# A change to a kernel

A Trainium2 kernel in raw Bass. Each change is traced through the code before it is run; then its result is given, and at the end why.

## The inputs

From the reference program:

~~~python
kernel_name = 'mk_early_fusion_embed_d1_tok_img1024_r4_407cf3'
~~~

The reference program's inputs, by name, type and shape:

~~~text
x: float32 [8, 1, 256, 256]
x_txt: int32 [8, 128]
L0_tok_vector_field: float32 [256, 256, 2]
L0_tok_nabla_w: float32 [2, 1, 3, 3]
L0_tok_div_w: float32 [1, 2, 3, 3]
L0_txt_emb: float32 [8000, 256]
L0_txt_Wq: float32 [4, 256, 256]
L0_txt_Wk: float32 [4, 256, 256]
L0_txt_Wv: float32 [4, 256, 256]
L0_txt_Wc: float32 [4, 256, 256]
L0_txt_W1: float32 [4, 256, 1024]
L0_txt_b1: float32 [4, 1024]
L0_txt_W2: float32 [4, 1024, 256]
L0_txt_b2: float32 [4, 256]
L0_txt_g1: float32 [4, 256]
L0_txt_be1: float32 [4, 256]
L0_txt_g2: float32 [4, 256]
L0_txt_be2: float32 [4, 256]
L0_attn_sink_bias: float32 []
L0_attn_Wq: float32 [256, 256]
L0_attn_bq: float32 [256]
L0_attn_Wk: float32 [64, 256]
L0_attn_bk: float32 [64]
L0_attn_Wv: float32 [64, 256]
L0_attn_bv: float32 [64]
L0_attn_Wo: float32 [256, 256]
L0_attn_bo: float32 [256]
L0_ffn_W_fc: float32 [1024, 256]
L0_ffn_W_proj: float32 [256, 1024]
~~~

## The kernel

This version passes the check below. Parts that the changes do not touch are left out, as marked.

~~~python
from contextlib import ExitStack
import concourse.bass as bass
from concourse import mybir
F32 = mybir.dt.float32
BF16 = mybir.dt.bfloat16
I32 = mybir.dt.int32
U32 = mybir.dt.uint32
ALU = mybir.AluOpType
ACT = mybir.ActivationFunctionType
AX = mybir.AxisListType
P = 128
B, IMG = 8, 256
D, KC = 256, 2
SEQ = 128
VOCAB = 8000
LAYERS, TH, TKD, M = 4, 16, 16, 1024
MC = M // P
TOK = IMG + SEQ
TT = TOK // P
WIN, FH, FKV, HD = 64, 8, 2, 32
EPS = 1e-5
ITERS = 10
PAIRS = B // 2
RPP = IMG // 64
SLOTS = 2 * ITERS
HALF = 8
MASKED = -65536.0
STEPS = 5
SCALE_T = float(TKD) ** -0.5
SCALE_F = float(HD) ** -0.5
ORDER = [("A", 0), ("A", 1), ("F", 0), ("A", 2), ("F", 1), ("A", 3), ("F", 2), ("F", 3)]
SLOTS_IN = {"A": 3, "F": 2}
def build(nc, d, out):
    with ExitStack() as ctx:
        def sb(name, shape, dt=F32):
            return ctx.enter_context(nc.sbuf_tensor(name, shape, dt))
        def ps(name, shape, dt=F32):
            return ctx.enter_context(nc.psum_tensor(name, shape, dt))
        def sem(name):
            return ctx.enter_context(nc.semaphore(name))
        filtered = nc.dram_tensor("filtered", (2, B, IMG, IMG), F32, kind="Internal").ap()
        ident = sb("ident", [P, P])
        ident_h = sb("ident_h", [P, P], BF16)
# ... lines 44 to 47 left out
        mask = sb("mask", [P, 2, 4, P], BF16)
        head_mask = sb("head_mask", [P, HALF])
        ones_pad = sb("ones_pad", [P, 2, 2 * TKD])
        pow_half = sb("pow_half", [P, 4])
        row_mask = sb("row_mask", [P, 4])
        bq_m = sb("bq_m", [P, KC, 4])
# ... lines 54 to 63 left out
        tok_idx = sb("tok_idx", [P, B], U32)
        h = sb("h", [P, B, D])
        w_attn = sb("w_attn", [P, KC, 4 * D])
        w1 = sb("w1", [P, KC, M])
        w2 = sb("w2", [P, MC, D])
        vecs = sb("vecs", [P, 5, D])
# ... lines 70 to 85 left out
        o_all = sb("o_all", [P, PAIRS, RPP, IMG])
# ... lines 87 to 92 left out
        p0 = sb("p0", [P, RPP, IMG + 1])
# ... lines 94 to 100 left out
        bq_f = sb("bq_f", [P, KC])
# ... lines 102 to 111 left out
        xnT = sb("xnT", [P, KC, WIN + TOK])
        kT_f = sb("kT_f", [P, FKV, WIN + TOK])
# ... lines 114 to 128 left out
        def ringed(t):
            return t[:, 0:4 * (IMG + 2)].rearrange("p (r c) -> p r c", r=4)
# ... lines 131 to 144 left out
        quad = [s_flat[0][:, 0:512], s_flat[0][:, 512:1024], s_flat[1][:, 0:512], s_flat[1][:, 512:1024]]
        sums = [ps_m, quad[0]]
        t_flat = ps_t[:, :, :].rearrange("p a n -> p (a n)")
        t_heads = t_flat.rearrange("p (h k) -> p h k", h=HALF)
        halo_flat = halo[:, :, :].rearrange("p a n -> p (a n)")
        names = [
            "l_vec", "l_attn", "l_w1", "l_w2", "l_bc", "l_tok", "l_img", "l_fus", "st_img", "st_out", "g_emb",
            "l_taps",
            "c_pool", "c_scaled", "c_idx", "c_general",
            "pe_hT", "pe_q", "pe_k", "pe_v", "pe_s", "pe_pT", "pe_o", "pe_wc", "pe_ff1", "pe_ff2",
            "act_hT", "act_q", "act_k", "act_v", "act_exp", "act_pT", "act_ff1",
            "dve_max", "dve_attn", "dve_wc", "dve_ln1", "dve_ff2", "h_ready", "dve_stat", "pool_rstd", "pool_eps",
            "pe_halo", "act_tanh", "act_img", "dve_flux", "dve_div",
# ... lines 158 to 167 left out
        @block.sync
        def _(sp):
            sp.dma_start(taps[:, 0:18], d["nabla_w"].partition_broadcast(P)).then_inc(s["l_taps"], 16)
            sp.dma_start(taps[:, 18:36], d["div_w"].partition_broadcast(P)).then_inc(s["l_taps"], 16)
            sp.dma_start(tokens[:], d["tokens"]).then_inc(s["l_tok"], 16)
            sp.dma_start(pe[:], d["pe"]).then_inc(s["l_tok"], 16)
            for img in range(2):
                for comp in range(2):
                    sp.dma_start(vf[64 * img:64 * img + 64, comp], d["vf"][comp].rearrange("(p r) c -> p r c", r=RPP)).then_inc(s["l_img"], 16)
            for pair in range(PAIRS):
                sp.dma_start(o_all[:, pair], d["o"][2 * pair:2 * pair + 2].rearrange("b (p r) c -> (b p) r c", r=RPP)).then_inc(s["l_img"], 16)
            sp.dma_start(w_attn[:], d["w_attn"][0]).then_inc(s["l_attn"], 16)
            sp.dma_start(b1[:], d["b1"][0]).then_inc(s["l_bc"], 16)
            sp.dma_start(vecs[:], d["vecs"][0].partition_broadcast(P)).then_inc(s["l_vec"], 16)
            sp.dma_start(w1[:], d["w1"][0]).then_inc(s["l_w1"], 16)
            sp.dma_start(w2[:], d["w2"][0]).then_inc(s["l_w2"], 16)
            for t, n in ((wq_f, "wq_f"), (wk_f, "wk_f"), (wv_f, "wv_f"), (wo_f, "wo_f"), (w_fc, "w_fc"), (w_pr, "w_pr"), (bq_f, "bq_f"), (bk_f, "bk_f")):
                sp.dma_start(t[:], d[n]).then_inc(s["l_fus"], 16)
            for t, n in ((bv_f, "bv_f"), (bo_f, "bo_f"), (sink, "sink")):
                sp.dma_start(t[:], d[n].partition_broadcast(P)).then_inc(s["l_fus"], 16)
            sp.wait_ge(s["c_general"], 1)
            which = sp.value_load(general[0:1, 0:1], min_val=0, max_val=1)
            with sp.If(which > 0):
                for k in range(2):
                    sp.dma_start(gen_vf[k], d["vf"][k].rearrange("(p r) c -> p r c", r=2)).then_inc(s["gen_vf_in"], 16)
                def ring_rows(t, done):
                    sp.dma_start(t[1:P, 0], t[0:P - 1, 2]).then_inc(done, 16)
                    sp.dma_start(t[0:P - 1, 3], t[1:P, 1]).then_inc(done, 16)
                with sp.Fori(0, B) as b:
                    sp.wait_ge(s["gen_free"], b + 1)
                    sp.dma_start(gen_o, d["o"][bass.ds(b, 1)].rearrange("b (p r) c -> p (b r) c", r=2)).then_inc(s["gen_o_in"], 16)
                    with sp.Fori(0, ITERS) as it:
                        sp.wait_ge(s["gen_u_done"], (ITERS + 1) * b + it + 2)
# ... lines 201 to 204 left out
                    sp.wait_ge(s["gen_out"], b + 1)
                    sp.dma_start(filtered[1][bass.ds(b, 1)].rearrange("b (p r) c -> p (b r) c", r=2), gen_w).then_inc(s["gen_st"], 16)
                sp.wait_ge(s["gen_st"], 16 * B)
            def store_pair(l):
                sp.wait_ge(s["act_img"], l + 1)
                dst = filtered[0].rearrange("(a b) (p r) c -> a (b p) r c", b=2, r=RPP)
                dst = dst[l] if isinstance(l, int) else dst[bass.ds(l, 1)].rearrange("a p r c -> p (a r) c")
                sp.dma_start(dst, f_out[:]).then_inc(s["st_img"], 16)
            with sp.Fori(0, LAYERS - 1) as l:
                sp.wait_ge(s["pe_wc"], 4 * l + 4)
                sp.dma_start(w_attn[:], d["w_attn"][bass.ds(l + 1, 1)].rearrange("a p c n -> p (a c) n")).then_inc(s["l_attn"], 16)
                sp.wait_ge(s["pe_ff1"], 16 * l + 16)
                sp.dma_start(w1[:], d["w1"][bass.ds(l + 1, 1)].rearrange("a p c n -> p (a c) n")).then_inc(s["l_w1"], 16)
                sp.wait_ge(s["pe_ff2"], 4 * l + 4)
                sp.dma_start(w2[:], d["w2"][bass.ds(l + 1, 1)].rearrange("a p c n -> p (a c) n")).then_inc(s["l_w2"], 16)
                sp.wait_ge(s["h_ready"], 4 * l + 8)
                sp.dma_start(vecs[:], d["vecs"][bass.ds(l + 1, 1)].partition_broadcast(P).rearrange("p a v n -> p (a v) n")).then_inc(s["l_vec"], 16)
                sp.wait_ge(s["act_ff1"], 16 * l + 16)
                sp.dma_start(b1[:], d["b1"][bass.ds(l + 1, 1)].rearrange("a p m -> p (a m)")).then_inc(s["l_bc"], 16)
                store_pair(l)
            store_pair(LAYERS - 1)
            sp.wait_ge(s["st_img"], 16 * PAIRS + 16)
            out_v = out.rearrange("b (t p) n -> b p t n", p=P)
            def load_x(b, j):
                src = filtered[bass.ds(which, 1), bass.ds(b, 1)].rearrange("w b (t p) c -> p (w b t) c", p=P)
                sp.dma_start(x[:, j, 0:2], src).then_inc(l_x[j], 16)
            def store(b, j):
                sp.wait_ge(s["f_out"], b + 3)
                sp.dma_start(out_v[bass.ds(b, 1)].rearrange("b p t n -> p (b t) n"), res[:, j]).then_inc(s["st_out"], 16)
            for j in range(2):
                load_x(j, j)
            with sp.Fori(0, B // 2 - 1) as g:
                for j in range(2):
                    sp.wait_ge(s["f_y"], 2 * g + j + 2)
                    load_x(2 * g + 2 + j, j)
                for j in range(2):
                    store(2 * g + j, j)
            for j in range(2):
                store(B - 2 + j, j)
            sp.wait_ge(s["st_out"], 16 * B + 16)
        @block.gpsimd
        def _(pool):
            c = 0
            def const(ins):
                nonlocal c
                ins.then_inc(s["c_pool"], 1)
                c += 1
                pool.wait_ge(s["c_pool"], c)
            const(pool.memset(ones[:], 1.0))
            const(pool.memset(mask[:], 0.0))
            const(pool.affine_select(out=ident[:], in_=ones[:, 0:P], compare_op=ALU.is_equal, fill=0.0, base=0, pattern=[[-1, P]], channel_multiplier=1))
            const(pool.tensor_copy(ident_h[:], ident[:]))
            const(pool.affine_select(out=up_shift[:], in_=ones[:, 0:P], compare_op=ALU.is_equal, fill=0.0, base=-1, pattern=[[-1, P]], channel_multiplier=1))
            const(pool.affine_select(out=down_shift[:], in_=ones[:, 0:P], compare_op=ALU.is_equal, fill=0.0, base=1, pattern=[[-1, P]], channel_multiplier=1))
            const(pool.memset(up_shift[:, 63:64], 0.0))
            const(pool.memset(down_shift[:, 64:65], 0.0))
            const(pool.memset(edge[:], 0.0))
            const(pool.memset(edge[:, 63:64], -1.0))
            const(pool.memset(edge[:, 127:128], -1.0))
            const(pool.memset(pow_half[:], -0.5))
            const(pool.memset(eps_c[:], EPS))
            for first in range(2):
                for half in range(2):
                    m = mask[64 * half:64 * half + 64, first]
                    const(pool.affine_select(out=m, in_=m, compare_op=ALU.is_gt, fill=MASKED, base=0, pattern=[[0, 4], [1, P]], channel_multiplier=-1))
                    const(pool.affine_select(out=m, in_=m, compare_op=ALU.is_ge, fill=MASKED, base=WIN, pattern=[[0, 4], [-1, P]], channel_multiplier=1))
                    if first and half == 0:
                        const(pool.affine_select(out=m, in_=m, compare_op=ALU.is_ge, fill=MASKED, base=-WIN, pattern=[[0, 4], [1, P]], channel_multiplier=0))
            const(pool.memset(v_f[:, :, :, HD:], 1.0))
            const(pool.memset(v[:], 0.0))
            const(pool.memset(ones_pad[:], 0.0))
            for o in range(2):
                const(pool.memset(ones_pad[:, o, TKD * o:TKD * o + TKD], 1.0))
            for t in (xnT[:, :, 0:WIN], kT_f[:, :, 0:WIN], p0[:, :, 0:1]):
                const(pool.memset(t, 0.0))
            const(pool.memset(u[:, :, IMG:], -1.0))
            pool.wait_ge(s["c_idx"], 1)
            for b in range(B):
                pool.indirect_dma_start(h[:, b, :], None, d["emb"], bass.IndirectOffsetOnAxis(ap=tok_idx[:, b:b + 1], axis=0)).then_inc(s["g_emb"], 16)
            with pool.Fori(0, 2 * LAYERS * PAIRS) as n:
                pool.wait_ge(s["dve_stat"], n + 1)
                pool.tensor_tensor(var_eps[:, 0:2], mv[:, 0:2, 1], eps_c[:, 0:2], ALU.add).then_inc(s["pool_eps"], 1)
                pool.wait_ge(s["pool_eps"], n + 1)
                pool.tensor_tensor(rstd[:, 0:2], var_eps[:, 0:2], pow_half[:, 0:2], ALU.pow).then_inc(s["pool_rstd"], 1)
            with pool.Fori(0, 2 * B) as n:
                pool.wait_ge(s["f_stat"], n + 1)
                pool.tensor_tensor(var_eps[:], mv[:, :, 1], eps_c[:, 0:TT], ALU.add).then_inc(s["f_eps"], 1)
                pool.wait_ge(s["f_eps"], n + 1)
                pool.tensor_tensor(rstd[:], var_eps[:], pow_half[:, 0:TT], ALU.pow).then_inc(s["f_rstd"], 1)
        N_CONST = 13 + 9 + 5 + 3 + 1
        @block.tensor
        def _(pe_):
            mm, tr = pe_.matmul, pe_.transpose
            def filter_slot(l, k):
                if k % 2 == 0:
                    pe_.wait_ge(s["act_tanh"], ITERS * l + k // 2 + 1)
                    mm(halo[:, 0], up_shift[:], u[:, 0, 0:IMG], start=True, stop=False)
                    mm(halo[:, 0], edge[:], ones[0:1, 0:IMG], start=False, stop=True).then_inc(s["pe_halo"], 1)
                else:
                    pe_.wait_ge(s["dve_flux"], ITERS * l + k // 2 + 1)
                    mm(halo[:, 1], down_shift[:], p1[:, RPP - 1], start=True, stop=True).then_inc(s["pe_halo"], 1)
            def turn_h(l, place, bank):
                what, i = ORDER[place]
                pe_.wait_ge(s["h_ready"] if what == "A" else s["dve_ln1"], 4 * l + i + 1)
                for t in range(2):
                    for c in range(KC):
                        last = tr(bank[:, D * c + P * t:D * c + P * t + P], h[:, 2 * i + t, P * c:P * c + P], ident[:])
                last.then_inc(s["pe_hT"], 1)
            def scores(l, i, n):
                t, g = n // 2, n % 2
                if n == 0:
                    pe_.wait_ge(s["act_q"], 4 * l + i + 1)
                if n == 1:
                    pe_.wait_ge(s["act_v"], 4 * l + i + 1)
                if n < 2:
                    pe_.wait_ge(s["act_k"], 8 * l + 2 * i + g + 1)
                for half in range(2):
                    last = mm(ps_s[g][:, 4 * half:4 * half + 4].rearrange("p h k -> p (h k)"), qT[:, g, P * t:P * t + P],
                              km[:, g, t, 4 * half:4 * half + 4].rearrange("p h k -> p (h k)"), start=True, stop=True)
                last.then_inc(s["pe_s"], 1)
            def turn_probs(l, i, n, done):
                pe_.wait_ge(s["act_exp"], 16 * l + 4 * i + n + 1)
                if n == 0:
                    pe_.wait_ge(s["dve_ff2"], 4 * l + done + 1)
                    pe_.wait_ge(s["dve_wc"], 4 * l + i + 1)
                for hh in range(HALF):
                    last = tr(t_heads[:, hh], prob[:, n % 2, hh], ident[:])
                last.then_inc(s["pe_pT"], 1)
            def attend(l, i, n):
                t, g = n // 2, n % 2
                pe_.wait_ge(s["act_pT"], 16 * l + 4 * i + n + 1)
                for den in range(2):
                    for o in range(2):
                        for j in range(4):
                            hh = 2 * j + o
                            w = ones_pad[:, o] if den else v[:, t, HALF * g + hh]
                            last = mm(sums[t][32 * j:32 * j + 32, D * den + P * g:D * den + P * g + P], w, probT[:, hh],
                                      start=(o == 0), stop=(o == 1), skip_group_check=True)
                if g == 1:
                    last.then_inc(s["pe_o"], 1)
            def project(dst, w, m):
                for c in range(KC):
                    last = mm(dst, w_attn[:, c, D * w + P * m:D * w + P * m + P], hT[:, c], start=(c == 0), stop=(c == KC - 1))
                return last
            def ff1(l, i, ms):
                for m in ms:
                    for c in range(KC):
                        last = mm(quad[(m // 2 + 1) % 4][:, D * (m % 2):D * (m % 2) + D], w1[:, c, P * m:P * m + P], hT[:, c], start=(c == 0), stop=(c == KC - 1))
                    if m % 2:
                        last.then_inc(s["pe_ff1"], 1)
# ... lines 355 to 445 left out
            def tile_turn(n, t):
                pe_.wait_ge(s["f_exp"], TT * n + t + 1)
                if t == 0:
                    pe_.wait_ge(s["f_v"], n + 1)
                for hh in range(FH):
                    last = tr(t_heads[:, hh], prob[:, t % 2, hh], ident[:])
                last.then_inc(s["f_pT_ps"], 1)
            def tile_attend(n, t):
                pe_.wait_ge(s["f_pT"], TT * n + t + 1)
                if t:
                    pe_.wait_ge(s["f_attn"], TT * n + t)
                for hh in range(FH):
                    for half in range(2):
                        last = mm(ps_m[WIN * half:WIN * half + WIN, 33 * hh:33 * hh + 33], probT[:, hh, WIN * half:WIN * half + WIN],
                                  v_f[:, 2 * t + half, hh // 4], start=True, stop=True)
                last.then_inc(s["f_o"], 1)
            def fuse_a(n, j):
                pe_.wait_ge(s["f_xn"], n + 1)
                for c in range(KC):
                    bank = ps_m if c == 0 else halo_flat
                    for t in range(TT):
                        last = tr(bank[:, P * t:P * t + P], xn[:, t, P * c:P * c + P], ident[:])
                last.then_inc(s["f_xnT_ps"], 1)
                pe_.wait_ge(s["f_xnT"], n + 1)
                for m in range(KC):
                    for c in range(KC):
                        last = mm(quad[m][:, 0:TOK], wq_f[:, c, P * m:P * m + P], xnT[:, c, WIN:], start=(c == 0), stop=(c == KC - 1))
                last.then_inc(s["f_q_ps"], 1)
                for m in range(FKV):
                    for c in range(KC):
                        last = mm(quad[2 + m][:, 0:TOK], wk_f[:, c, m], xnT[:, c, WIN:], start=(c == 0), stop=(c == KC - 1))
                last.then_inc(s["f_k_ps"], 1)
                pe_.wait_ge(s["f_z"], n - j + 1)
                pe_.wait_ge(s["f_y"], n + 1)
                for w in range(2 * TT):
                    for c in range(KC):
                        last = mm(ps_t[:, 0, 64 * w:64 * w + 64], xnT[:, c, WIN * w:WIN * w + P], wv_f[:, c], start=(c == 0), stop=(c == KC - 1))
                last.then_inc(s["f_v_ps"], 1)
                pe_.wait_ge(s["f_q"], n + 1)
                pe_.wait_ge(s["f_k"], n + 1)
                tile_scores(n, 0)
                tile_scores(n, 1)
                tile_turn(n, 0)
                tile_scores(n, 2)
                tile_attend(n, 0)
                tile_turn(n, 1)
                tile_attend(n, 1)
                tile_turn(n, 2)
                tile_attend(n, 2)
                pe_.wait_ge(s["f_attn"], TT * n + TT)
                for c in range(KC):
                    bank = ps_m if c == 0 else halo_flat
                    for t in range(TT):
                        last = tr(bank[:, P * t:P * t + P], attn_f[:, t, P * c:P * c + P], ident[:])
                last.then_inc(s["f_oT_ps"], 1)
                pe_.wait_ge(s["f_oT"], n + 1)
                for t in range(TT):
                    for c in range(KC):
                        last = mm(t_flat[:, D * t:D * t + D], attnT_f[:, c, P * t:P * t + P], wo_f[:, c], start=(c == 0), stop=(c == KC - 1))
                last.then_inc(s["f_y_ps"], 1)
            def fuse_f(n, j):
# ... lines 507 to 523 left out
                            pe_.wait_ge(s["f_sq"], MC * n + m + 1)
                        if t == 0 and m == 0 and j == 1:
                            pe_.wait_ge(s["f_z"], n + 1)
                        last = mm(t_flat[:, D * t:D * t + D], hid_f[:, m, P * t:P * t + P], w_pr[:, m], start=(m == 0), stop=(m == MC - 1))
                last.then_inc(s["f_z_ps"], 1)
            pe_.wait_ge(s["l_fus"], 16 * 11)
            with pe_.Fori(0, B // 2) as g:
                for j in range(2):
                    fuse_a(2 * g + j, j)
                for j in range(2):
                    fuse_f(2 * g + j, j)
        @block.scalar
        def _(act):
            A = act.activation
            pending = []
            def flush():
                while pending:
                    pending.pop(0)()
            def filter_slot(l, k):
                if k % 2 == 0:
                    return
                def later():
                    act.wait_ge(s["dve_div"], ITERS * l + k // 2 + 1)
                    if k < SLOTS - 1:
                        A(u[:, :, 0:IMG], fa, ACT.Tanh).then_inc(s["act_tanh"], 1)
                    else:
                        act.wait_ge(s["st_img"], 16 * l + 16)
                        A(f_out[:], fa, ACT.Copy, scale=2.0).then_inc(s["act_img"], 1)
                pending.append(later)
            def exps(l, i, n):
                act.wait_ge(s["dve_max"], 16 * l + 4 * i + n + 1)
                for hh in range(HALF):
                    last = A(prob[:, n % 2, hh], ps_s[n % 2][:, hh], ACT.Exp, bias=neg_max[:, n % 2, hh:hh + 1])
                last.then_inc(s["act_exp"], 1)
            def probs_out(l, i, n):
                act.wait_ge(s["pe_pT"], 16 * l + 4 * i + n + 1)
                A(probT[:].rearrange("p h k -> p (h k)"), t_flat, ACT.Copy).then_inc(s["act_pT"], 1)
            def h_out(l, place, bank):
                act.wait_ge(s["pe_hT"], 8 * l + place + 1)
                A(hT[:].rearrange("p c n -> p (c n)"), bank, ACT.Copy).then_inc(s["act_hT"], 1)
            def keys_out(l, i, g):
                act.wait_ge(s["pe_k"], 8 * l + 2 * i + g + 1)
                for hh in range(HALF):
                    last = A(km[:, g, :, hh], quad[2 + g][:, 0:D].rearrange("p (t k) -> p t k", t=2), ACT.Copy, scale=head_mask[:, hh:hh + 1])
                last.then_inc(s["act_k"], 1)
# ... lines 569 to 597 left out
            def part_f(l, i, place, slot):
                act.wait_ge(s["l_bc"], 16 * l + 16)
                for m in range(MC):
                    if m == 4:
# ... lines 602 to 613 left out
            with act.If(act.value_load(general[0:1, 0:1], min_val=0, max_val=1) > 0):
                own = gen_u[:, 1:3, 1:IMG + 1]
                def sigmoid(src, count):
                    act.wait_ge(s["gen_u_done"], count)
                    A(own, src, ACT.Tanh).then_inc(s["gen_tanh"], 1)
                    act.wait_ge(s["gen_tanh"], count)
                    A(own, own, ACT.Copy, scale=0.5, bias=0.5).then_inc(s["gen_u_done"], 1)
# ... lines 621 to 624 left out
                    with act.Fori(0, ITERS) as it:
                        act.wait_ge(s["gen_div"], ITERS * b + it + 1)
                        sigmoid(gen_w, (ITERS + 1) * b + it + 2)
                act.wait_ge(s["gen_out"], B)
                act.wait_ge(s["gen_st"], 16 * B)
            act.wait_ge(s["c_pool"], N_CONST)
            act.wait_ge(s["l_img"], 16 * 8)
            act.wait_ge(s["c_scaled"], 3)
            with act.Fori(0, LAYERS) as l:
                A(u[:, :, 0:IMG], o_all[:, bass.ds(l, 1)].rearrange("p a r c -> p (a r) c"), ACT.Tanh).then_inc(s["act_tanh"], 1)
                h_out(l, 0, ps_m[:])
                slot = 0
                for place, (what, i) in enumerate(ORDER):
                    (part_a if what == "A" else part_f)(l, i, place, slot)
                    slot += SLOTS_IN[what]
                flush()
            def tile_exps(n, t):
                act.wait_ge(s["f_max"], TT * n + t + 1)
                for hh in range(FH):
                    last = A(prob[:, t % 2, hh], ps_s[t % 2][:, hh], ACT.Exp, bias=neg_max[:, t, hh:hh + 1])
                last.then_inc(s["f_exp"], 1)
                A(sink_e[:, t], neg_max[:, t], ACT.Exp, bias=sink[:]).then_inc(s["f_sink"], 1)
            def tile_probs(n, t):
                act.wait_ge(s["f_pT_ps"], TT * n + t + 1)
                A(probT[:].rearrange("p h k -> p (h k)"), t_flat, ACT.Copy).then_inc(s["f_pT"], 1)
            def halves(dst, n_sem, n, done):
                act.wait_ge(n_sem, n + 1)
                A(dst[0], ps_m[:, 0:TOK], ACT.Copy)
                A(dst[1], halo_flat[:, 0:TOK], ACT.Copy).then_inc(done, 1)
            def fuse_a(n, j):
                halves([xnT[:, c, WIN:] for c in range(KC)], s["f_xnT_ps"], n, s["f_xnT"])
                act.wait_ge(s["f_q_ps"], n + 1)
                for m in range(KC):
                    for r in range(4):
                        last = A(qz[:, r, m], quad[m][:, 0:TOK], ACT.Identity, scale=row_mask[:, r:r + 1], bias=bq_m[:, m, r:r + 1])
                last.then_inc(s["f_q"], 1)
                act.wait_ge(s["f_k_ps"], n + 1)
                for m in range(FKV):
                    last = A(kT_f[:, m, WIN:], quad[2 + m][:, 0:TOK], ACT.Identity, bias=bk_f[:, m:m + 1])
                last.then_inc(s["f_k"], 1)
                tile_exps(n, 0)
                tile_exps(n, 1)
                tile_probs(n, 0)
                tile_probs(n, 1)
                tile_exps(n, 2)
                tile_probs(n, 2)
                halves([attnT_f[:, c] for c in range(KC)], s["f_oT_ps"], n, s["f_oT"])
            def fuse_f(n, j):
                halves([xn2T[:, c] for c in range(KC)], s["f_xn2T_ps"], n, s["f_xn2T"])
                for m in range(MC + j):
                    if m < MC:
                        act.wait_ge(s["f_h_ps"], MC * n + m + 1)
                        A(hid_f[:, m], quad[m % 4][:, 0:TOK], ACT.Relu).then_inc(s["f_relu"], 1)
                    if j and m:
                        act.wait_ge(s["f_relu"], MC * n + m)
                        A(hid_f[:, m - 1], hid_f[:, m - 1], ACT.Square).then_inc(s["f_sq"], 1)
                act.wait_ge(s["f_z_ps"], n + 1)
                act.wait_ge(s["f_out"], n + 1)
                A(y_in[:, j], t_flat[:, 0:TT * D], ACT.Copy).then_inc(s["f_z"], 1)
# ... lines 684 to 689 left out
        def _(dve):
            chain = [0]
            def tick(ins):
                chain[0] += 1
                ins.then_inc(s["chain"], 1)
                return chain[0]
            def link(ins):
                dve.wait_ge(s["chain"], tick(ins))
            def restart():
                dve.wait_ge(s["chain"], chain[0])
                dve.sem_clear(s["chain"])
                chain[0] = 0
# ... lines 702 to 706 left out
            dve.sem_inc(s["f_out"], 2)
            dve.wait_ge(s["l_tok"], 32)
            link(dve.tensor_copy(tok_f[:], tokens[:]))
            link(ts(tok_f[:], tok_f[:], float(-VOCAB), float(VOCAB - 1), ALU.max, ALU.min))
            link(ts(tok_neg[:], tok_f[:], 0.0, float(VOCAB), ALU.is_lt, ALU.mult))
            tt(tok_idx[:], tok_f[:], tok_neg[:], ALU.add).then_inc(s["c_idx"], 1)
            link(dve.memset(taps_std[:], 0.0))
            for at, val in ((4, -1.0), (7, 1.0), (13, -1.0), (14, 1.0), (19, -1.0), (22, 1.0), (30, -1.0), (31, 1.0)):
# ... lines 715 to 721 left out
            with dve.If(dve.value_load(general[0:1, 0:1], min_val=0, max_val=1) > 0):
                def taps9(dst, src, at, more):
                    for k in range(9):
                        view = src[:, k // 3:k // 3 + 2, k % 3:k % 3 + IMG]
                        if k == 0 and not more:
                            link(ts(dst, view, taps[:, at:at + 1], None, ALU.mult))
                        else:
                            link(stt(dst, view, taps[:, at + k:at + k + 1], dst, ALU.mult, ALU.add))
                dve.sem_inc(s["gen_free"], 1)
                dve.sem_inc(s["gen_u_done"], 1)
                for t in (*gen_p, gen_u):
                    last = dve.memset(t, 0.0)
                    tick(last) if t is not gen_u else last.then_inc(s["gen_zero"], 1)
                dve.wait_ge(s["gen_zero"], 1)
                dve.wait_ge(s["gen_vf_in"], 32)
                restart()
                with dve.Fori(0, B) as b:
# ... lines 739 to 741 left out
                    with dve.Fori(0, ITERS) as it:
# ... lines 743 to 750 left out
                        tick(tt(gen_p[0][:, 1:3, 1:IMG + 1], gen_q, gen_vf[0], ALU.mult))
                        tt(gen_p[1][:, 1:3, 1:IMG + 1], gen_q, gen_vf[1], ALU.mult).then_inc(s["gen_flux"], 1)
                        dve.wait_ge(s["gen_halo_p"], 64 * n)
                        taps9(gen_t, gen_p[0], 18, False)
                        taps9(gen_t, gen_p[1], 27, True)
                        tt(gen_w, gen_o, gen_t, ALU.subtract).then_inc(s["gen_div"], 1)
                        restart()
                    dve.wait_ge(s["gen_u_done"], (ITERS + 1) * (b + 1) + 1)
                    ts(gen_w, gen_w, 2.0, None, ALU.mult).then_inc(s["gen_out"], 1)
                    dve.wait_ge(s["gen_st"], 16 * b + 16)
                    dve.sem_inc(s["gen_free"], 1)
            dve.wait_ge(s["l_img"], 16 * 8)
            link(ts(vq[:], vf[:], 0.25, None, ALU.mult))
            dve.wait_ge(s["c_pool"], N_CONST)
            for hh in range(HALF):
                tick(dve.tensor_reduce(head_mask[:, hh:hh + 1], ident[:, TKD * hh:TKD * hh + TKD], AX.X, ALU.add))
            for r in range(4):
                tick(dve.tensor_reduce(row_mask[:, r:r + 1], ident[:, 32 * r:32 * r + 32], AX.X, ALU.add))
            dve.wait_ge(s["chain"], chain[0])
            ts(row_mask[:], row_mask[:], SCALE_F, None, ALU.mult).then_inc(s["c_scaled"], 1)
            dve.wait_ge(s["c_scaled"], 1)
            dve.wait_ge(s["l_fus"], 16 * 11)
            for m in range(KC):
                ts(bq_m[:, m], row_mask[:], bq_f[:, m:m + 1], None, ALU.mult).then_inc(s["c_scaled"], 1)
            dve.wait_ge(s["g_emb"], 16 * B)
            tt(h[:], h[:], pe[:].unsqueeze(1).to_broadcast([P, B, D]), ALU.add).then_inc(s["h_ready"], 4)
            dve.wait_ge(s["h_ready"], 4)
            p0_done = [0]
            def flux(l, k):
                dve.wait_ge(s["pe_halo"], SLOTS * l + k + 1)
                tt(fa[:, 0:RPP - 1], u[:, 1:RPP, 0:IMG], u[:, 0:RPP - 1, 0:IMG], ALU.subtract)
                ta = tick(tt(fa[:, RPP - 1], halo[:, 0], u[:, RPP - 1, 0:IMG], ALU.subtract))
                tb = tick(tt(fb, u[:, :, 1:], u[:, :, 0:IMG], ALU.subtract))
                dve.wait_ge(s["chain"], ta)
                tick(tt(fa, fa, vq[:, 0], ALU.mult))
                dve.wait_ge(s["chain"], tb)
                link(tt(fb, fb, vq[:, 1], ALU.mult))
                link(tt(fa, fa, fb, ALU.add))
                link(stt(q_st, q_st, 0.0, fa, ALU.max, ALU.subtract))
                stt(p1[:], q_st, 0.0, vf[:, 0], ALU.max, ALU.mult).then_inc(s["dve_flux"], 1)
                p0_done[0] = tick(stt(p0[:, :, 1:], q_st, 0.0, vf[:, 1], ALU.max, ALU.mult))
                dve.wait_ge(s["dve_flux"], ITERS * l + k // 2 + 1)
            def divergence(l, k):
                tick(tt(fa[:, 1:RPP], p1[:, 1:RPP], p1[:, 0:RPP - 1], ALU.subtract))
                dve.wait_ge(s["chain"], p0_done[0])
                tick(tt(fb, p0[:, :, 1:], p0[:, :, 0:IMG], ALU.subtract))
                dve.wait_ge(s["pe_halo"], SLOTS * l + k + 1)
                link(tt(fa[:, 0], p1[:, 0], halo[:, 1], ALU.subtract))
                link(tt(fa, fa, fb, ALU.add))
                tt(fa, o_all[:, bass.ds(l, 1)].rearrange("p a r c -> p (a r) c"), fa, ALU.subtract).then_inc(s["dve_div"], 1)
            def filter_slot(l, k):
                if k % 2 == 0:
                    flux(l, k)
                else:
                    divergence(l, k)
            def head_max(l, i, n):
                dve.wait_ge(s["pe_s"], 16 * l + 4 * i + n + 1)
                link(dve.tensor_reduce(rmax[:, n % 2], ps_s[n % 2][:], AX.X, ALU.max))
                ts(neg_max[:, n % 2], rmax[:, n % 2], -1.0, None, ALU.mult).then_inc(s["dve_max"], 1)
            def normalise(l, i, t):
                dve.wait_ge(s["pe_o"], 8 * l + 2 * i + t + 1)
                nums, dens = (sums[t][:, D * k:D * k + D].rearrange("p (c n) -> p c n", c=KC) for k in range(2))
                link(dve.reciprocal(rden[:, t], dens))
                tt(attnT[:, :, P * t:P * t + P], nums, rden[:, t], ALU.mult).then_inc(s["dve_attn"], 1)
            def moments(src, n, done):
                for t in range(n):
                    tick(dve.bn_stats(stats[:, t], src[:, t]))
                dve.wait_ge(s["chain"], chain[0])
                for t in range(n):
                    last = dve.bn_aggr(mv[:, t], stats[:, t])
                    tick(last) if t < n - 1 else last.then_inc(done, 1)
            def text_residual(n, i, ps_in, add, freed):
                hp = h[:, 2 * i:2 * i + 2]
                wide = lambda r: vecs[:, r].unsqueeze(1).to_broadcast([P, 2, D])
                tt(hp, ps_in.rearrange("p (t n) -> p t n", t=2), hp, ALU.add).then_inc(freed, 1)
                dve.wait_ge(freed, n + 1)
                if add is not None:
                    link(tt(hp, hp, wide(add), ALU.add))
                return hp, wide
            def norm_start(l, what, i, order):
# ... lines 831 to 834 left out
                else:
                    dve.wait_ge(s["pe_ff2"], n)
                    dve.wait_ge(s["dve_ln1"], n)
                    dve.wait_ge(s["l_vec"], 16 * l + 16)
                    hp, wide = text_residual(n, i, ps_t[:, 0], 2, s["dve_ff2"])
                moments(hp, 2, s["dve_stat"])
                def norm_end():
                    dve.wait_ge(s["dve_stat"], 8 * l + order)
                    dve.wait_ge(s["pool_rstd"], 8 * l + order)
                    for t in range(2):
                        tick(ts(hp[:, t], hp[:, t], mv[:, t, 0:1], rstd[:, t:t + 1], ALU.subtract, ALU.mult))
                    dve.wait_ge(s["chain"], chain[0])
                    gain, bias, done = (0, 1, s["dve_ln1"]) if what == "A" else (3, 4, s["h_ready"])
                    dve.wait_ge(s["l_vec"], 16 * l + 16)
                    link(tt(hp, hp, wide(gain), ALU.mult))
                    tt(hp, hp, wide(bias), ALU.add).then_inc(done, 1)
                return norm_end
            restart()
# ... lines 853 to 876 left out
                            norm_end()
                        filter_slot(l, slot + 1)
                        norm_end = norm_start(l, what, i, place + 1)
                    slot += SLOTS_IN[what]
                norm_end()
                restart()
            def order_of(g, j, which):
                return 4 * g + {("x", 0): 1, ("x", 1): 2, ("res", 0): 3, ("res", 1): 4}[which, j]
            def joined_norm(n, src, dst, count, done):
                moments(src, TT, s["f_stat"])
                dve.wait_ge(s["f_stat"], count)
                dve.wait_ge(s["f_rstd"], count)
                for t in range(TT):
                    last = ts(dst[:, t], src[:, t], mv[:, t, 0:1], rstd[:, t:t + 1], ALU.subtract, ALU.mult)
                    tick(last) if t < TT - 1 else last.then_inc(done, 1)
            def tile_max(n, t):
                dve.wait_ge(s["f_s"], TT * n + t + 1)
                link(dve.tensor_reduce(rmax[:, t % 2], ps_s[t % 2][:], AX.X, ALU.max))
                ts(neg_max[:, t], rmax[:, t % 2], sink[:], -1.0, ALU.max, ALU.mult).then_inc(s["f_max"], 1)
            def tile_normalise(n, t):
                dve.wait_ge(s["f_o"], TT * n + t + 1)
                dve.wait_ge(s["f_sink"], TT * n + t + 1)
                o = ps_m[:, 0:33 * FH].rearrange("p (h k) -> p h k", h=FH)
                link(tt(den[:].unsqueeze(2), o[:, :, HD:], sink_e[:, t].unsqueeze(2), ALU.add))
                link(dve.reciprocal(rden_f[:], den[:]))
                tt(attn_f[:, t].rearrange("p (h k) -> p h k", h=FH), o[:, :, 0:HD], rden_f[:].unsqueeze(2).to_broadcast([P, FH, HD]), ALU.mult).then_inc(s["f_attn"], 1)
            def prepare(g, n, j):
                dve.wait_ge(l_x[j], 16 * g + 16)
                ts(x[:, j, 2], h[:, bass.ds(n, 1)].rearrange("p a n -> p (a n)"), 1.0, None, ALU.mult).then_inc(s["f_xt"], 1)
                dve.wait_ge(s["f_xt"], n + 1)
                joined_norm(n, x[:, j], xn, order_of(g, j, "x"), s["f_xn"])
            def fuse_a(g, n, j):
                dve.wait_ge(s["f_v_ps"], n + 1)
                tt(v_f[:, :, :, 0:HD], ps_t[:, 0, 0:64 * 2 * TT].rearrange("p (w j k) -> p w j k", w=2 * TT, j=FKV),
                   bv_f[:].rearrange("p (j k) -> p j k", j=FKV).unsqueeze(1).to_broadcast([P, 2 * TT, FKV, HD]), ALU.add).then_inc(s["f_v"], 1)
                tile_max(n, 0)
                tile_max(n, 1)
                tile_max(n, 2)
                for t in range(TT):
                    tile_normalise(n, t)
                if j == 0:
                    prepare(g, n + 1, 1)
                dve.wait_ge(s["f_y_ps"], n + 1)
                dve.wait_ge(s["st_out"], 32 * g + 16)
                rj = res[:, j]
                tt(rj, t_flat[:, 0:TT * D].rearrange("p (t n) -> p t n", t=TT), x[:, j], ALU.add).then_inc(s["f_y"], 1)
                dve.wait_ge(s["f_y"], n + 2)
                link(tt(rj, rj, bo_f[:].unsqueeze(1).to_broadcast([P, TT, D]), ALU.add))
                joined_norm(n, rj, xn2[:, j], order_of(g, j, "res"), s["f_xn2"])
            def squares(n):
                for m in range(MC):
                    dve.wait_ge(s["f_relu"], MC * n + m + 1)
                    tt(hid_f[:, m], hid_f[:, m], hid_f[:, m], ALU.mult).then_inc(s["f_sq"], 1)
            def spike_steps(n, j):
                dve.wait_ge(s["f_z"], n + 2)
                dve.wait_ge(s["f_out"], n + 2)
                y = y_in[:, j]
                rj = res[:, j].rearrange("p t n -> p (t n)")
                tick(ts(mem, y, 1.0, None, ALU.mult))
                link(ts(spikes, y, 1.0, None, ALU.is_gt))
                for step in range(1, STEPS):
                    link(stt(mem_t, mem, 0.9, y, ALU.mult, ALU.add))
                    link(stt(mem, mem, 1.0, mem_t, ALU.is_gt, ALU.subtract, reverse1=True))
                    link(stt(spikes, mem, 1.0, spikes, ALU.is_gt, ALU.add))
                stt(rj, spikes, 1.0 / STEPS, rj, ALU.mult, ALU.add).then_inc(s["f_out"], 1)
            def two_batches(g, last):
                for j in range(2):
                    fuse_a(g, 2 * g + j, j)
                squares(2 * g)
                spike_steps(2 * g, 0)
                if not last:
                    prepare(g + 1, 2 * g + 2, 0)
                spike_steps(2 * g + 1, 1)
                restart()
# ... lines 951 to 955 left out
def kernel(**inputs):
# ... lines 957 to 960 left out
    I = {k: np.asarray(v) for k, v in inputs.items()}
    def chunks(w):
        return np.ascontiguousarray(np.swapaxes(w.reshape(*w.shape[:-2], -1, P, w.shape[-1]), -3, -2))
# ... lines 964 to 970 left out
    arrays = {
# ... lines 972 to 990 left out
        "bk_f": np.tile(a["bk"].reshape(FKV, HD), (1, 4)).T,
# ... lines 992 to 997 left out
    for name, arr in arrays.items():
        arr = np.ascontiguousarray(arr)
        feeds["in_" + name] = arr
        d[name] = nc.dram_tensor("in_" + name, arr.shape, _mybir.dt.from_np(arr.dtype), kind="ExternalInput").ap()
    out = nc.dram_tensor("out", (B, TOK, D), F32, kind="ExternalOutput").ap()
# ... lines 1003 to 1006 left out
~~~

## The check

Each version is built for the chip and then run in the instruction-level simulator with its race detector on. The run must end, and the outputs must be finite and agree with the reference within bounds. A version can fail by a data race, a semaphore race, a deadlock, NaN or inf, wrong values, a read of memory that it has not written, or a refusal by the build. The simulator fills memory that was never written with NaN and refuses most reads of bytes that still belong to an earlier tile.

## Change 1, to the kernel above

~~~diff
--- before.py
+++ after.py
@@ -148,7 +148,7 @@
         t_heads = t_flat.rearrange("p (h k) -> p h k", h=HALF)
         halo_flat = halo[:, :, :].rearrange("p a n -> p (a n)")
         names = [
-            "l_vec", "l_attn", "l_w1", "l_w2", "l_bc", "l_tok", "l_img", "l_fus", "st_img", "st_out", "g_emb",
+            "l_vec", "l_attn", "l_w1", "l_w2", "l_bc", "l_tok", "l_img", "l_fus", "st_img", "st_out", "g_emb", "g_emb_first", "l_img_rest",
             "l_taps",
             "c_pool", "c_scaled", "c_idx", "c_general",
             "pe_hT", "pe_q", "pe_k", "pe_v", "pe_s", "pe_pT", "pe_o", "pe_wc", "pe_ff1", "pe_ff2",
@@ -171,16 +171,19 @@
             sp.dma_start(taps[:, 18:36], d["div_w"].partition_broadcast(P)).then_inc(s["l_taps"], 16)
             sp.dma_start(tokens[:], d["tokens"]).then_inc(s["l_tok"], 16)
             sp.dma_start(pe[:], d["pe"]).then_inc(s["l_tok"], 16)
+            sp.dma_start(w_attn[:], d["w_attn"][0]).then_inc(s["l_attn"], 16)
+            load_images = lambda k: sp.dma_start(o_all[:, k], d["o"][2 * k:2 * k + 2].rearrange("b (p r) c -> (b p) r c", r=RPP))
+            load_images(0).then_inc(s["l_img"], 16)
             for img in range(2):
                 for comp in range(2):
                     sp.dma_start(vf[64 * img:64 * img + 64, comp], d["vf"][comp].rearrange("(p r) c -> p r c", r=RPP)).then_inc(s["l_img"], 16)
-            for pair in range(PAIRS):
-                sp.dma_start(o_all[:, pair], d["o"][2 * pair:2 * pair + 2].rearrange("b (p r) c -> (b p) r c", r=RPP)).then_inc(s["l_img"], 16)
-            sp.dma_start(w_attn[:], d["w_attn"][0]).then_inc(s["l_attn"], 16)
+            sp.wait_ge(s["g_emb"], 16 * (B - 2))
+            sp.dma_start(vecs[:], d["vecs"][0].partition_broadcast(P)).then_inc(s["l_vec"], 16)
             sp.dma_start(b1[:], d["b1"][0]).then_inc(s["l_bc"], 16)
-            sp.dma_start(vecs[:], d["vecs"][0].partition_broadcast(P)).then_inc(s["l_vec"], 16)
             sp.dma_start(w1[:], d["w1"][0]).then_inc(s["l_w1"], 16)
             sp.dma_start(w2[:], d["w2"][0]).then_inc(s["l_w2"], 16)
+            for pair in range(1, PAIRS):
+                load_images(pair).then_inc(s["l_img_rest"], 16)
             for t, n in ((wq_f, "wq_f"), (wk_f, "wk_f"), (wv_f, "wv_f"), (wo_f, "wo_f"), (w_fc, "w_fc"), (w_pr, "w_pr"), (bq_f, "bq_f"), (bk_f, "bk_f")):
                 sp.dma_start(t[:], d[n]).then_inc(s["l_fus"], 16)
             for t, n in ((bv_f, "bv_f"), (bo_f, "bo_f"), (sink, "sink")):
@@ -222,17 +225,18 @@
                 sp.wait_ge(s["act_ff1"], 16 * l + 16)
                 sp.dma_start(b1[:], d["b1"][bass.ds(l + 1, 1)].rearrange("a p m -> p (a m)")).then_inc(s["l_bc"], 16)
                 store_pair(l)
-            store_pair(LAYERS - 1)
-            sp.wait_ge(s["st_img"], 16 * PAIRS + 16)
             out_v = out.rearrange("b (t p) n -> b p t n", p=P)
             def load_x(b, j):
                 src = filtered[bass.ds(which, 1), bass.ds(b, 1)].rearrange("w b (t p) c -> p (w b t) c", p=P)
                 sp.dma_start(x[:, j, 0:2], src).then_inc(l_x[j], 16)
+            sp.wait_ge(s["st_img"], 16 * (LAYERS - 1) + 16)
+            for j in range(2):
+                load_x(j, j)
+            store_pair(LAYERS - 1)
+            sp.wait_ge(s["st_img"], 16 * LAYERS + 16)
             def store(b, j):
                 sp.wait_ge(s["f_out"], b + 3)
                 sp.dma_start(out_v[bass.ds(b, 1)].rearrange("b p t n -> p (b t) n"), res[:, j]).then_inc(s["st_out"], 16)
-            for j in range(2):
-                load_x(j, j)
             with sp.Fori(0, B // 2 - 1) as g:
                 for j in range(2):
                     sp.wait_ge(s["f_y"], 2 * g + j + 2)
@@ -242,6 +246,8 @@
             for j in range(2):
                 store(B - 2 + j, j)
             sp.wait_ge(s["st_out"], 16 * B + 16)
+        N_CONST = 13 + 4
+        N_CONST_ALL = N_CONST + 2 + 9 + 3
         @block.gpsimd
         def _(pool):
             c = 0
@@ -251,9 +257,7 @@
                 c += 1
                 pool.wait_ge(s["c_pool"], c)
             const(pool.memset(ones[:], 1.0))
-            const(pool.memset(mask[:], 0.0))
             const(pool.affine_select(out=ident[:], in_=ones[:, 0:P], compare_op=ALU.is_equal, fill=0.0, base=0, pattern=[[-1, P]], channel_multiplier=1))
-            const(pool.tensor_copy(ident_h[:], ident[:]))
             const(pool.affine_select(out=up_shift[:], in_=ones[:, 0:P], compare_op=ALU.is_equal, fill=0.0, base=-1, pattern=[[-1, P]], channel_multiplier=1))
             const(pool.affine_select(out=down_shift[:], in_=ones[:, 0:P], compare_op=ALU.is_equal, fill=0.0, base=1, pattern=[[-1, P]], channel_multiplier=1))
             const(pool.memset(up_shift[:, 63:64], 0.0))
@@ -263,6 +267,20 @@
             const(pool.memset(edge[:, 127:128], -1.0))
             const(pool.memset(pow_half[:], -0.5))
             const(pool.memset(eps_c[:], EPS))
+            const(pool.memset(p0[:, :, 0:1], 0.0))
+            const(pool.memset(u[:, :, IMG:], -1.0))
+            pool.wait_ge(s["c_idx"], 1)
+            for b in range(B):
+                rows = pool.indirect_dma_start(h[:, b, :], None, d["emb"], bass.IndirectOffsetOnAxis(ap=tok_idx[:, b:b + 1], axis=0))
+                rows.then_inc(s["g_emb_first" if b < 2 else "g_emb"], 16)
+                if b == 1:
+                    const(pool.memset(v[:], 0.0))
+                    const(pool.memset(ones_pad[:], 0.0))
+                    for o in range(2):
+                        const(pool.memset(ones_pad[:, o, TKD * o:TKD * o + TKD], 1.0))
+                    assert c == N_CONST
+            const(pool.memset(mask[:], 0.0))
+            const(pool.tensor_copy(ident_h[:], ident[:]))
             for first in range(2):
                 for half in range(2):
                     m = mask[64 * half:64 * half + 64, first]
@@ -271,16 +289,9 @@
                     if first and half == 0:
                         const(pool.affine_select(out=m, in_=m, compare_op=ALU.is_ge, fill=MASKED, base=-WIN, pattern=[[0, 4], [1, P]], channel_multiplier=0))
             const(pool.memset(v_f[:, :, :, HD:], 1.0))
-            const(pool.memset(v[:], 0.0))
-            const(pool.memset(ones_pad[:], 0.0))
-            for o in range(2):
-                const(pool.memset(ones_pad[:, o, TKD * o:TKD * o + TKD], 1.0))
-            for t in (xnT[:, :, 0:WIN], kT_f[:, :, 0:WIN], p0[:, :, 0:1]):
+            for t in (xnT[:, :, 0:WIN], kT_f[:, :, 0:WIN]):
                 const(pool.memset(t, 0.0))
-            const(pool.memset(u[:, :, IMG:], -1.0))
-            pool.wait_ge(s["c_idx"], 1)
-            for b in range(B):
-                pool.indirect_dma_start(h[:, b, :], None, d["emb"], bass.IndirectOffsetOnAxis(ap=tok_idx[:, b:b + 1], axis=0)).then_inc(s["g_emb"], 16)
+            assert c == N_CONST_ALL
             with pool.Fori(0, 2 * LAYERS * PAIRS) as n:
                 pool.wait_ge(s["dve_stat"], n + 1)
                 pool.tensor_tensor(var_eps[:, 0:2], mv[:, 0:2, 1], eps_c[:, 0:2], ALU.add).then_inc(s["pool_eps"], 1)
@@ -291,7 +302,6 @@
                 pool.tensor_tensor(var_eps[:], mv[:, :, 1], eps_c[:, 0:TT], ALU.add).then_inc(s["f_eps"], 1)
                 pool.wait_ge(s["f_eps"], n + 1)
                 pool.tensor_tensor(rstd[:], var_eps[:], pow_half[:, 0:TT], ALU.pow).then_inc(s["f_rstd"], 1)
-        N_CONST = 13 + 9 + 5 + 3 + 1
         @block.tensor
         def _(pe_):
             mm, tr = pe_.matmul, pe_.transpose
@@ -527,6 +537,7 @@
                         last = mm(t_flat[:, D * t:D * t + D], hid_f[:, m, P * t:P * t + P], w_pr[:, m], start=(m == 0), stop=(m == MC - 1))
                 last.then_inc(s["f_z_ps"], 1)
             pe_.wait_ge(s["l_fus"], 16 * 11)
+            pe_.wait_ge(s["c_pool"], N_CONST_ALL)
             with pe_.Fori(0, B // 2) as g:
                 for j in range(2):
                     fuse_a(2 * g + j, j)
@@ -628,8 +639,8 @@
                 act.wait_ge(s["gen_out"], B)
                 act.wait_ge(s["gen_st"], 16 * B)
             act.wait_ge(s["c_pool"], N_CONST)
-            act.wait_ge(s["l_img"], 16 * 8)
-            act.wait_ge(s["c_scaled"], 3)
+            act.wait_ge(s["l_img"], 16 * 5)
+            act.wait_ge(s["c_scaled"], 1)
             with act.Fori(0, LAYERS) as l:
                 A(u[:, :, 0:IMG], o_all[:, bass.ds(l, 1)].rearrange("p a r c -> p (a r) c"), ACT.Tanh).then_inc(s["act_tanh"], 1)
                 h_out(l, 0, ps_m[:])
@@ -638,6 +649,9 @@
                     (part_a if what == "A" else part_f)(l, i, place, slot)
                     slot += SLOTS_IN[what]
                 flush()
+                act.wait_ge(s["l_img_rest"], 16 * (PAIRS - 1))
+            act.wait_ge(s["c_scaled"], 3)
+            act.wait_ge(s["c_pool"], N_CONST_ALL)
             def tile_exps(n, t):
                 act.wait_ge(s["f_max"], TT * n + t + 1)
                 for hh in range(FH):
@@ -759,7 +773,7 @@
                     ts(gen_w, gen_w, 2.0, None, ALU.mult).then_inc(s["gen_out"], 1)
                     dve.wait_ge(s["gen_st"], 16 * b + 16)
                     dve.sem_inc(s["gen_free"], 1)
-            dve.wait_ge(s["l_img"], 16 * 8)
+            dve.wait_ge(s["l_img"], 16 * 5)
             link(ts(vq[:], vf[:], 0.25, None, ALU.mult))
             dve.wait_ge(s["c_pool"], N_CONST)
             for hh in range(HALF):
@@ -769,11 +783,11 @@
             dve.wait_ge(s["chain"], chain[0])
             ts(row_mask[:], row_mask[:], SCALE_F, None, ALU.mult).then_inc(s["c_scaled"], 1)
             dve.wait_ge(s["c_scaled"], 1)
-            dve.wait_ge(s["l_fus"], 16 * 11)
-            for m in range(KC):
-                ts(bq_m[:, m], row_mask[:], bq_f[:, m:m + 1], None, ALU.mult).then_inc(s["c_scaled"], 1)
-            dve.wait_ge(s["g_emb"], 16 * B)
-            tt(h[:], h[:], pe[:].unsqueeze(1).to_broadcast([P, B, D]), ALU.add).then_inc(s["h_ready"], 4)
+            pe_rows = pe[:].unsqueeze(1)
+            dve.wait_ge(s["g_emb_first"], 32)
+            tt(h[:, 0:2], h[:, 0:2], pe_rows.to_broadcast([P, 2, D]), ALU.add).then_inc(s["h_ready"], 1)
+            dve.wait_ge(s["g_emb"], 16 * (B - 2))
+            tt(h[:, 2:], h[:, 2:], pe_rows.to_broadcast([P, B - 2, D]), ALU.add).then_inc(s["h_ready"], 3)
             dve.wait_ge(s["h_ready"], 4)
             p0_done = [0]
             def flux(l, k):
@@ -880,6 +894,10 @@
                     slot += SLOTS_IN[what]
                 norm_end()
                 restart()
+                dve.wait_ge(s["l_img_rest"], 16 * (PAIRS - 1))
+            dve.wait_ge(s["l_fus"], 16 * 11)
+            for m in range(KC):
+                ts(bq_m[:, m], row_mask[:], bq_f[:, m:m + 1], None, ALU.mult).then_inc(s["c_scaled"], 1)
             def order_of(g, j, which):
                 return 4 * g + {("x", 0): 1, ("x", 1): 2, ("res", 0): 3, ("res", 1): 4}[which, j]
             def joined_norm(n, src, dst, count, done):
~~~

### Trace

1. The hunks, in order.
 - Names: adds semaphores `g_emb_first` and `l_img_rest`.
 - SP preamble: `w_attn` moves up. `l_img` now carries image pair 0 and four `vf` loads. SP waits for `g_emb`. `vecs` goes ahead of `b1`, and pairs 1..3 go on `l_img_rest`.
 - SP tail: `load_x(0,0)` and `load_x(1,1)` come before `store_pair(3)`, behind `st_img`.
 - Pool: `N_CONST` and `N_CONST_ALL`. The `p0` and `u` memsets move up, the gathers come after them, `v` and `ones_pad` come after gather 1, and `mask`, `ident_h`, `v_f`, `xnT`, `kT_f` come after all gathers.
 - PE: waits `c_pool` for `N_CONST_ALL` before the fusion loop.
 - ACT: smaller early waits, a wait at the end of the loop body, two waits after the loop.
 - DVE: `l_img` 80, the position add split in two, `bq_m` moved after the layer loop.

2. Does the constant count match? Before the gathers: `ones`, `ident`, `up_shift`, `down_shift`, two shift memsets, three `edge`, `pow_half`, `eps_c` make 11; `p0` and `u` make 13. At `b == 1`: `v`, `ones_pad` and two halves make 17, so `assert c == N_CONST` holds. Then `mask` and `ident_h` make 19. The selects are 2+2 for `first=0` and 3+2 for `first=1`, giving 28. `v_f`, `xnT`, `kT_f` give 31 = 17+2+9+3. Each `const` waits for its own count before the next is issued, so 17 means exactly the first 17.

3. Who reads the late constants? With 17 met, `ident`, the shifts, `edge`, `ones`, `p0`, `u`, `v` and `ones_pad` are written, which covers the printed text and filter uses (`turn_h`, `filter_slot`, `attend`, `divergence`). `v_f`, `xnT[:, c, WIN*w:...]` and the pads of `kT_f` are read by PE in fusion, after `pe_.wait_ge(s["c_pool"], N_CONST_ALL)`. ACT writes `xnT[:, c, WIN:]` after its own wait for 31. DVE writes `v_f[..., 0:HD]`, disjoint from the memset of `HD:`. The use of `mask` and `ident_h` is in `tile_scores`, left out; its printed callers lie behind the PE wait.

4. Can Pool and SP stall each other? SP waits `g_emb >= 96`. Pool issues the six gathers that supply 96 after `c_idx`, which DVE increments after `l_tok` 32. SP issued those two loads earlier in the same stream. DVE reaches `c_idx` before any printed wait on `c_pool`. Pool's memsets inside the gather loop wait only on `c_pool`, fed by Pool. There is no cycle, and SP then issues `vecs`, `b1`, `w1`, `w2`, pairs 1..3 and the fusion weights.

5. Gather totals: `b` = 0, 1 give `g_emb_first` 32; `b` = 2..7 give `g_emb` 96. Both DVE waits ask for the full total, so partial increments from two DMAs in flight cannot satisfy them; the Trainium skill's DMA page warns about exactly that mixture. `h[:, 0:2]` and `h[:, 2:]` match the two groups.

6. `h_ready` goes 0 → 1 → 4. `turn_h` for `("A", 0)` waits for 1 and reads `h[:, 0]` and `h[:, 1]`, the slice of the first add. `("A", 1)` at layer 0 waits for 2, met only by the second add, since 1 is not 2. Both increments come from DVE, whose queue is strict FIFO. DVE waits for 4 before going on, so layer counts 4l+4 are as before. `pe` was covered by `l_tok` 32.

7. Images: one pair and four `vf` loads give 5*16 = 80, the new waits on ACT and DVE. At l = 0 the Tanh and `divergence` read pair 0 only. Both engines wait `l_img_rest >= 48` at the end of the loop body, so l = 1 and l = 3 read pairs that have landed.
 Could the register-indexed read `o_all[:, bass.ds(l, 1)]` count as touching pairs 1..3 at l = 0? The two output `store`s, j = 0 and 1, already write `out_v[bass.ds(b, 1)]` with neither waiting for the other's completion, and that version passes. Register slices are therefore judged by their actual addresses.

8. `c_scaled`: ACT now waits for 1 before the layers. The `row_mask` scaling that raises it follows `dve.wait_ge(s["chain"], chain[0])`, so every `head_mask` reduction is complete. `bq_m` is written after the loop, after `l_fus` 176, with `row_mask` already waited for, and raises the count to 3. ACT waits for 3 before fusion, which also covers `sink` and `bk_f`. DVE's own `l_fus` wait precedes its uses of `bv_f`, `bo_f` and `sink`. PE can already run ahead into `fuse_a`, but it stops at `f_xn`, which DVE increments only later. No cycle.

9. Early `load_x`: `store_pair(0..2)` add 48. ACT's `st_img` 16*l+16 at l = 0, and the earlier final wait of 80 after four stores, show an initial 16; the line is left out. So 64 means exactly stores 0..2, and no later store has been issued. The loads read images 0 and 1 (pair 0), while `store_pair(3)` writes images 6 and 7. With `which` = 1 the source is `filtered[1]`, complete at `gen_st` 128. The later loads follow the wait for 80.

10. What did the removed order protect? Previously `l_x` implied `act_img` 4, hence ACT's last read of `fa`. Now DVE's first `prepare` can write `x[:, 0, 2]` and `xn` while ACT still copies `fa` to `f_out`, and the DMA itself may write `x` during layer 3. The names are distinct; `fa`, `fb`, `q_st` and `mem` are passed bare, so they may be views, and the lines that declare them and `x`, `xn` are left out. No printed line shows an overlap. `mem` and `spikes` are written only after `f_z`, which ACT raises after its copy of `fa` in queue order.

11. PSUM at that crossing: `fuse_a` writes `ps_m` and `halo_flat` after `f_xn`. DVE raises that after its own last reads of `halo`, `ps_m` and `ps_t`. `quad` is written after `f_xnT`, which ACT raises after its text work. No ACT reader of `ps_m` or `halo` remains that the printed handshakes leave open, though `part_f` is partly left out.

12. `w_attn` moves up with the same semaphore and single increment of 16; `vecs` and `b1` have separate semaphores. The printed waits (`l_bc`, `l_vec`) keep their values. The added operands are slices of existing forms, with no new engine restriction; space grows by two semaphores only.

13. Weighing: every count checked agrees, and each moved write is waited for before its first printed read. The riskiest new access is the early `load_x` into `x` beside `store_pair(3)`. It is closed by `sp.wait_ge(s["st_img"], 16 * (LAYERS - 1) + 16)` and the disjoint images. The remaining doubt is an unseen overlap of `x` or `xn` with the filter's scratch. The forecast is a pass.

Verdict before the run: it passes the check (chance of passing: 81 in 100).

### Result

The version failed with a data race.

~~~text
RaceCondition: Serialization hazard (Pool instruction with Q7 core 4 reading SBUF partitions 64-79 then Pool instruction with Q7 core 0 reading SBUF partitions 64-79): the earlier instruction completes at semaphore $111 >= 32 and engine Pool has only waited for $111 >= 0 when the current instruction issues; two Q7 cores both reading, or both writing, the same 16 SBUF partitions at the same time can corrupt data and hang the Pool engine (seen on trn2 hardware). Make the Pool engine wait for the earlier instruction's completion before it issues the current one.
Earlier instruction:
I-291 :  PL DMACopy out=[dt.float32@h_set+256:[[2048, 128], [1, 256]]] in=[dt.float32@in_emb_set:[[256, 8000], [1, 256]], dt.uint32@tok_idx_set+1:[[8, 128], [1, 1]], R[Pool_last_index_289]] queue=qPoolDynamic mode=Copy oob_is_err=True cce_op=AluOpType.bypass single_packet=False ant_dge_precooked=False  update:S[g_emb_first]+=16
Current instruction:
I-330 :  PL TensorScalarAffineSelect out=[dt.bfloat16@mask_set+65536:[[1024, 64], [1, 512]]] in=[R[Pool_val_-947912704_331], dt.bfloat16@mask_set+65536:[[1024, 64], [1, 512]]] base=0 pattern=[[0, 4], [1, 128]] channel_multiplier=-1 compare_op=AluOpType.is_gt fill_value=nan  update:S[c_pool]++1
~~~

## Trying a fix

The earlier instruction is gather 1, writing `h` at +256. It reads `tok_idx` over 128 partitions from 0, so core 4 reads 64-79; it completes at `g_emb_first` 32. The current one is the select on `mask[64 * half:64 * half + 64, first]` with `half` 1. Its operand starts at partition 64, so its core 0 reads 64-79. Before the change every select ran before the gathers. Moving the selects behind them set this off: `const` waits only on `c_pool`, so Pool has waited for `g_emb_first` 0. Gathers 2..7, counted by `g_emb` to 96, leave the same gap, before both values of `first`. Pool must wait for both totals before the selects. Waiting just there keeps the early gathers; moving the selects back would undo the new order.

~~~diff
--- before.py
+++ after.py
@@ -282,4 +282,6 @@
             const(pool.memset(mask[:], 0.0))
             const(pool.tensor_copy(ident_h[:], ident[:]))
+            pool.wait_ge(s["g_emb_first"], 32)
+            pool.wait_ge(s["g_emb"], 16 * (B - 2))
             for first in range(2):
                 for half in range(2):
~~~

Two gathers give 32 and six give 96, so all eight have completed before any select starts at partition 64. They depend only on `tok_idx` and issue earlier in Pool's stream, so the waits close no cycle. The constant counts stay 17 and 31. The memset of `mask` and the `ident_h` copy start at partition 0 and keep the core mapping. The remaining risk is a hidden overlap of early-loaded `x`, or of `xn`, with filter scratch. Chance of passing: 80 in 100.

The patched version passed the check.

The run confirms that Pool's waits for 32 and 96 close the reported pair and that no second fault shows in the check; the patched version was not run on a chip. It cures the fault, since both waits stand for completed gathers. The wait for `g_emb` was not tested alone. The `half` = 0 selects start at partition 0 and lose their overlap with the gathers; waiting only before the `half` = 1 selects would keep some of it.

## Why change 1 failed

The rule comes from the message: two Q7 cores must not both be reading, or both writing, the same 16 SBUF partitions, and Pool must wait for the earlier instruction's completion before it issues the later one. In the passing kernel each select had completed, by its own `const` wait, before any gather was issued. The hazard is real on trn2; whether this pair would overlap on a chip is not run.

The trace in hindsight. What steps 2 and 3 state about counts and later readers holds, but neither covers the moved selects. Step 2 recorded that "Each `const` waits for its own count before the next is issued", which covers only `c_pool`; the gathers between the constants raise other semaphores. Step 3 asked who reads `mask` later, not what Pool still had in flight when it is written. Step 5 checked the gather semaphores for DVE only.

Step 12's "no new engine restriction" assumed that unchanged operands stay safe beside new neighbours, and there the trace went wrong. Step 13 called the early `load_x` the riskiest new access and an unseen overlap of `x` or `xn` the remaining doubt; the patched version keeps that load and passes, so the riskiest change lay elsewhere, in the moved selects, and the forecast of a pass was wrong.

The printed code showed the fault: eight gathers over all 128 partitions of `tok_idx`, no `pool.wait_ge` on `g_emb` or `g_emb_first`, then selects starting at `64 * half`. With cores counted from the start partition, the `half` = 1 selects use cores 0 to 3 where the gathers use cores 4 to 7.

Step 7 leaned on the passing version's stores as evidence of how register slices are judged, which is weak support.

To carry over. When Pool compute instructions are moved behind indirect DMAs that Pool issues, compare the start partitions of their operands: if a different Q7 core then touches the same 16 partitions in the same way, Pool must wait for something that implies the DMA's completion before it issues them, and waits on counts that only Pool compute instructions raise do not supply it.
